# A change to a kernel

A Trainium2 kernel in raw Bass. Each change is traced through the code before it is run; then its result is given, and at the end why.

## The kernel

This version passes the check below. Parts that the changes do not touch are left out, as marked.

~~~python
from contextlib import ExitStack
import concourse.bass as bass
from concourse import mybir
import numpy as np
F32 = mybir.dt.float32
BF16 = mybir.dt.bfloat16
U32 = mybir.dt.uint32
I32 = mybir.dt.int32
ALU = mybir.AluOpType
ACT = mybir.ActivationFunctionType
AX = mybir.AxisListType
P = 128
BATCH, SEQ = 4, 512
TILES = SEQ // P
# ... lines 15 to 17 left out
AH, AD = 16, 8
# ... lines 19 to 29 left out
DEPTH, LH, LD, WIN = 6, 16, 64, 32
PAIRS = LH // 2
INNER = LH * LD
# ... lines 33 to 53 left out
def build(nc, I, out):
    with ExitStack() as ctx:
        def sb(name, shape, dt=F32):
            return ctx.enter_context(nc.sbuf_tensor(name, shape, dt))
        def sem(name):
            return ctx.enter_context(nc.semaphore(name))
        bank = ctx.enter_context(nc.psum_tensor("bank", [P, 8, 512], F32))
# ... lines 61 to 67 left out
        rotC = sb("rotC", [P, TILES, 2 * LD])
        rotS = sb("rotS", [P, TILES, 2 * LD])
        maskw = sb("maskw", [P, 2, P], BF16)
        maskr = sb("maskr", [P, 512], BF16)
        moe_c = sb("moe_c", [P, 3, NE])
        packed = sb("packed", [P, len(PACKED) * P])
        packed_low = sb("packed_low", [64, len(PACKED_LOW) * P])
        def pair(names, j, n=2):
            return names[:, j * P:(j + n) * P].rearrange("p (a d) -> p a d", d=P)
        wdq, wdkv = packed[:, 0:64], packed[:, 64:P]
        wkr, wo, wq1, wk1 = (pair(packed, j) for j in (1, 3, 5, 7))
        wv1 = packed[:, 9 * P:10 * P]
        wuq, wuk, wuv = (packed_low[:, j * P:(j + 1) * P] for j in range(3))
        wqr = pair(packed_low, 3)
        bias = sb("bias", [P, 16])
        wqk = sb("wqk", [P, 2 * INNER])
        wvt = sb("wvt", [P, PAIRS, P])
        wol = sb("wol", [P, PAIRS, P])
        mw = sb("mw", [P, PAIRS, 2, P])
        w1 = sb("w1", [P, 2 * FF])
        w2 = sb("w2", [P, 3, P])
        lb = sb("lb", [P, 10])
        qks = sb("qks", [P, 2, LD])
        rotCl = sb("rotCl", [P, TILES, 2 * LD])
        rotSl = sb("rotSl", [P, TILES, 2 * LD])
        xc = sb("xc", [P, SEQ])
        sqn = sb("sqn", [P, SEQ])
        xn = xc
        tick = sb("tick", [P, 1])
        eps = sb("eps", [P, 1])
        xs = sb("xs", [P, 2, WIN + SEQ])
        xf = sb("xf", [P, SEQ])
        kbuf = sb("kbuf", [P, 7 * SEQ])
        kw = kbuf[:, 0:2 * PAIRS * (WIN + P)].rearrange("p (b c t) -> p b c t", b=2, c=PAIRS)
        qT = sb("qT", [P, 2, PAIRS, P])
        pxs = sb("pxs", [P, 2, PAIRS, 2, 2 * P])
        xnat = sb("xnat", [P, 2, 2, P])
        pflat = pxs[:, :, :, :, :].rearrange("p a c r t -> p (a c r t)")
        oTl = pflat[:, 0:4096].rearrange("p (a t) -> p a t", t=SEQ)
        vbuf = pflat[:, 4096:8192]
# ... lines 108 to 113 stand in the diff
        gates = sb("gates", [P, 3, SEQ])
        rstd = gates[:, 2, :]
        hT = sb("hT", [P, 3, SEQ])
        rstd_l = hT[:, 0, :]
        cq, ckv = hT[0:64, 0, :], hT[0:64, 1, :]
        tA, tB = gates[:, 0, :], gates[:, 1, :]
        qf, kf = gates[:, 2, :], hT[:, 2, :]
        parts_of = [v.bitcast(BF16).rearrange("p (a t) -> p a t", t=SEQ)
                    for v in (big[:, 0, 0:3 * SEQ], sc[:, 0:2, :].rearrange("p a t -> p (a t)")[:, 0:3 * SEQ])]
        nmp = big[:, 1, 0:512].rearrange("p (q c) -> p q c", c=P)
        nm, nmr = (big[:, 1, c:c + 64].rearrange("p (q h) -> p q h", h=AH) for c in (512, 576))
        nmb = big[:, 1, 640:672].bitcast(BF16).rearrange("p (q h) -> p q h", h=AH)
        nmT = big[:, 1, 768:1024].bitcast(BF16)
        tC = big[:, 1, 1024:1536]
        pT = big[:, 2:4, :].rearrange("p b (g t) -> p b g t", g=HG)
        qrow, krow = (pflat[:, 4096 * j:4096 * (j + 1)].bitcast(BF16) for j in range(2))
        qst, kst = (v.rearrange("p (n a t) -> p n a t", n=2, t=SEQ) for v in (qrow, krow))
        va = [mw[:, :, :, :].rearrange("p c r t -> p (c r t)").rearrange("p (c h e) -> p c h e", c=TILES, h=AH),
              qT[:, :, :, :].rearrange("p b c t -> p (b c t)").rearrange("p (c h e) -> p c h e", c=TILES, h=AH)]
        sA, sB, sC = sc[:, 2, 0:512], sc[:, 2, 512:1024], big[:, 1, 1536:2048]
        xc_of = [xc[:, :], rotCl[:, :, :].rearrange("p a t -> p (a t)")]
        sq_of = [sqn[:, :], rotSl[:, :, :].rearrange("p a t -> p (a t)")]
        oU = sc[:, 0:2, :].rearrange("p a (b t) -> p (a b) t", b=2)
        rinv = small[:, 0:2, :].rearrange("p a b -> p (a b)")
        on = sc[:, 3, 0:512].rearrange("p (b t) -> p b t", b=4)
        oT = sc[:, 3, 512:1024]
        ones = rotC[:, 0, :]
        xtok = sc[:, 0:2, :].rearrange("p a (b d) -> p (a b) d", d=P)
        idx = qks[:, :, 0:NT].bitcast(U32)
        rt = big[:, 1:3, :].rearrange("p a (b t) -> p (a b) t", t=256)
        rs = small
        RING = 4
        slots = [wqk[:, 0:1024], wqk[:, 1024:2048], wvt[:, :, :].rearrange("p a d -> p (a d)"), wol[:, :, :].rearrange("p a d -> p (a d)")]
        ew1 = [v[:, 0:512] for v in slots]
        ew2 = [v[:, 512:1024].rearrange("p (f d) -> p f d", f=4) for v in slots]
        xd = oTl[0:HC, :, :].rearrange("p a (b d) -> p (a b) d", d=P)
# ... lines 150 to 155 left out
        part_rows = nc.dram_tensor("part_rows", (BATCH, 2, 3, 2, AD, PAIRS_A * SEQ), BF16, kind="Internal").ap()
# ... lines 157 to 188 left out
        l_tab, l_xs, l_qk, l_raw, l_sq, l_ss, l_nr = (
            sem(n) for n in ("l_tab", "l_xs", "l_qk", "l_raw", "l_sq", "l_ss", "l_nr"))
        l_chr, l_chn, l_ln, l_gs = sem("l_chr"), sem("l_chn"), sem("l_ln"), sem("l_gs")
        l_rb, l_ra, l_aq, l_ak, l_yq, l_yk = (sem(n) for n in ("l_rb", "l_ra", "l_aq", "l_ak", "l_yq", "l_yk"))
# ... lines 193 to 207 left out
        def raws(i):
            return big[:, i % 2, :]
        def nrm(i):
            return small[:, 2 + i % 2, :]
        def rden(i):
            return small[:, 6, (i % 2) * LH:(i % 2 + 1) * LH]
# ... lines 214 to 227 left out
        def settle(eng):
            eng.sem_inc(settled, 1)
        def ln_mean_of(pe, src, b0):
            pe.matmul(bank[:, b0, :], mean_w[:, :], src, start=True, stop=True).then_inc(ln_mean, 1)
# ... lines 232 to 234 left out
        def ln_centre(dve, k, src, b0):
            dve.wait_ge(ln_mean, k + 1)
            dve.tensor_tensor(xc[:, :], src, bank[:, b0, :], ALU.subtract).then_inc(ln_c, 1)
# ... lines 238 to 240 left out
        def ln_squares(act, k):
            act.wait_ge(ln_c, k + 1)
            act.activation(sqn[:, :], xc[:, :], ACT.Square).then_inc(ln_sq, 1)
        def ln_inverse_root(act, k, dst, src):
            act.activation(dst, src, ACT.Ln, bias=eps[:, 0:1]).then_inc(ln_i, 1)
# ... lines 246 to 289 left out
        def norm_all_scalar(act, base):
            for b in range(BATCH):
                act.wait_ge(ln_c, base + b + 1)
                act.activation(squares_all[:, b, :], zT[:, b, :], ACT.Square).then_inc(ln_sq, 1)
# ... lines 294 to 326 left out
        def _(sp):
            sp.dma_start(ident[:, :], I["c_ident"]).then_inc(ld_x, 16)
            sp.dma_start(big[:, 0, :].rearrange("p (a d) -> p a d", d=P), xrows).then_inc(ld_x, 16)
            for dst, src in const_loads + weight_loads:
                sp.dma_start(dst, src).then_inc(ld_c, 16)
# ... lines 332 to 335 left out
            def load_layer(l, first):
                if not first:
                    sp.wait_ge(l_tab, l * 3)
                    settle(sp)
                for j, name in enumerate(("L0_ffn_q_scale", "L0_ffn_k_scale")):
                    sp.dma_start(qks[:, j, :], I[name][l, :].rearrange("(o d) -> o d", o=1).broadcast_to([P, LD])).then_inc(ld_s, 16)
                if not first:
                    sp.wait_ge(l_mm, l * 2)
                    settle(sp)
                sp.dma_start(wvt[:, :, :], I["wv_layers_t"][l, :, :].rearrange("(a p) d -> p a d", p=P)).then_inc(ld_w, 16)
                sp.dma_start(wol[:, :, :], I["L0_ffn_Wo"][l, :, :].rearrange("(a p) d -> p a d", p=P)).then_inc(ld_w, 16)
                if not first:
                    sp.wait_ge(l_qk, l * (2 * TILES * BATCH))
                    settle(sp)
                sp.dma_start(wqk[:, 0:INNER], I["L0_ffn_Wqkv"][l, :, 0:INNER]).then_inc(ld_q, 16)
                sp.dma_start(wqk[:, INNER:], I["L0_ffn_Wqkv"][l, :, INNER:2 * INNER]).then_inc(ld_k, 16)
                if not first:
                    sp.wait_ge(step_done, l * BATCH + LAYER0 + 1)
                    settle(sp)
# ... lines 355 to 370 left out
            def load_stacks(a, b, half):
# ... lines 372 to 376 left out
                for which in (1, 0):
                    for r in range(2):
                        for row, first, count, copies in GROUPS[which]:
                            src = part_rows[b, which, first:first + count, r, :, c:c + w]
                            if copies > 1:
                                src = src.broadcast_to([copies, AD, w])
                            o, at = 64 * r + row, (b % 2) * PAIRS_A * SEQ + c
                            sp.dma_start((qrow, krow)[which][o:o + AD * count * copies, at:at + w], src).then_inc(a_stk[b % 2][half], 16)
# ... lines 385 to 428 left out
        def _(pool):
            pool.memset(pflat, 0.0).then_inc(zeros_set, 1)
            pool.memset(xs[:, 0, 0:WIN + 1], 0.0).then_inc(init, 1)
            pool.memset(xs[:, 1, 0:WIN + 1], 0.0).then_inc(init, 1)
            pool.memset(eps[:, :], EPS).then_inc(init, 1)
            pool.memset(xf[:, 0:1], 0.0).then_inc(init, 1)
            pool.memset(three_halves, 1.5).then_inc(init, 1)
            def clear():
                pool.memset(nmp, 0.0).then_inc(a_clr, 1)
                for j in range(2):
                    pool.memset(va[j][:, :, :, AD + 1:], 0.0).then_inc(a_clr, 1)
                    pool.memset(va[j][:, :, :, AD:AD + 1], 1.0).then_inc(a_clr, 1)
            chp = Chain(pool, a_chp, 0)
            def values(a, b):
                n = a * BATCH + b
                pool.wait_ge(a_raw[a], (ORDER.index(b) + 1) * NEV[a])
                if b >= 2:
                    pool.wait_ge(a_pv, (n - 1) * UNITS)
                pool.tensor_copy(va[b % 2][:, :, :, 0:AD], zT[:, b, :].rearrange("p (c h d) -> p c h d", c=TILES, h=AH)).then_inc(a_vc, 1)
            def attention(a):
                pool.wait_ge(a_clr, 5 * a + 5)
                rope(pool, chp, a, 0, 1, (sA, sB, sC))
                values(a, 0)
                for b in ORDER[1:]:
                    rope(pool, chp, a, b, 0, (sA, sB, sC))
                    rope(pool, chp, a, b, 1, (sA, sB, sC))
                    if b == 1:
                        values(a, 1)
                values(a, 2)
                values(a, 3)
            clear()
            attention(0)
            pool.wait_ge(step_done, LAYER0 + 1)
            pool.memset(kflat, 0.0).then_inc(zeros_set, 1)
            def turn_swapped(T, i):
                pool.wait_ge(l_raw, 2 * T + 2)
# ... lines 465 to 471 stand in the diff
                pool.tensor_tensor(r4[:, :, :, 0:h], q4[:, :, :, h:], tab[:, :, :, 0:h], ALU.mult).then_inc(l_rb, 1)
                pool.tensor_tensor(r4[:, :, :, h:], q4[:, :, :, 0:h], tab[:, :, :, h:], ALU.mult).then_inc(l_rb, 1)
            def inverse_root(T, i):
                pool.wait_ge(l_gs, T + 1)
                settle(pool)
                ch = Chain(pool, l_chn, T * 3)
                y, s, u = nrm(i), small[:, 0, :], small[:, 4, :]
                ch.link(pool.tensor_tensor(u, y, y, ALU.mult))
                ch.link(pool.tensor_tensor(u, u, s, ALU.mult))
# ... lines 481 to 487 stand in the diff
                pool.wait_ge(l_rd, T + 1)
                p3 = probs(i).rearrange("p (h j) -> p h j", j=64)
                pool.tensor_tensor(p3, p3, rden(i).unsqueeze(2).broadcast_to([P, LH, 64]), ALU.mult).then_inc(l_pn, 1)
            def slot(it, l, b, i, ahead):
                T = it * TILES + i
                if i < TILES - 1:
                    pool.wait_ge(l_kd, T + 1)
                    settle(pool)
                    pool.tensor_copy(kw[:, (i + 1) % 2, :, 0:WIN], kw[:, i % 2, :, P:P + WIN]).then_inc(l_kh, 1)
# ... lines 497 to 508 stand in the diff
            add_keys(0, 0)
            turn_swapped(1, 1)
            layer_slots(pool, slot)
            pool.wait_ge(step_done, ATT1 + 1)
            pool.memset(pflat, 0.0).then_inc(zeros_set, 1)
            pool.memset(ones, 1.0).then_inc(zeros_set, 1)
            clear()
            attention(1)
            pool.wait_ge(m_zero, 5 * 16)
            pool.wait_ge(m_idx, 2)
            pool.wait_ge(m_tkc, 4)
            for i in range(NT):
                pool.indirect_dma_start(disp, bass.IndirectOffsetOnAxis(ap=idx[:, 0, i:i + 1], axis=0),
                                        xtok[:, i, :], None).then_inc(m_sc, 16)
            pool.wait_ge(m_sc, 16 * NT)
            pool.dma_start(xd, disp[0:SLOTS, :].rearrange("(a p) d -> p a d", p=HC)).then_inc(m_xd, 16)
            for e in range(NE):
                pool.wait_ge(m_yc, e + 1)
                pool.dma_start(yrow[e * CAP:(e + 1) * CAP, :].rearrange("(c p) d -> p c d", p=HC),
                               yo[:, e % 2, :, :]).then_inc(m_yo[e % 2], 16)
            for j in range(2):
                pool.wait_ge(m_yo[j], 16 * NE // 2)
            for i in range(NT):
                pool.indirect_dma_start(gat[:, i, :], None, yrow,
                                        bass.IndirectOffsetOnAxis(ap=idx[:, 1, i:i + 1], axis=0)).then_inc(m_g, 16)
        @block.tensor
        def _(pe):
            pe.wait_ge(ld_x, 32)
            xin = big[:, 0, :].rearrange("p (a d) -> p a d", d=P)
            for b in range(BATCH):
                for c in range(TILES):
                    t = pe.transpose(bank[:, b, c * P:(c + 1) * P], xin[:, b * TILES + c, :], ident[:, :])
                t.then_inc(x_tr, 1)
            pe.wait_ge(ld_c, LOADED)
            pe.wait_ge(x_in, BATCH)
# ... lines 544 to 554 left out
            def project_in(a, b, e):
                pos = ORDER.index(b)
                n = pos * NEV[a] + e
                w, src, dst, shift = projections(a, b)[e]
# ... lines 559 to 564 left out
                if shift is not None:
                    m = pe.matmul(bank[0:w.shape[1], n % 4, :], w, src, start=True, stop=True)
                else:
                    for c in range(TILES):
                        m = pe.matmul(bank[:, n % 4, c * P:(c + 1) * P], src[:, c * P:(c + 1) * P], w, start=True, stop=True)
# ... lines 570 to 676 left out
                turn_maxima(a, b, 1)
            def attention(a):
                pe.wait_ge(step_done, (ATT1 if a else 0) + 1)
                for b in range(2):
                    mean_in(a, b)
                    variance_in(a, b)
                for b in range(2):
                    for e in range(NEV[a]):
                        project_in(a, b, e)
                first_maxima(a)
                pe.wait_ge(a_raw[a], BATCH * NEV[a])
                pe.wait_ge(a_one, 64 * (a + 1))
                for b in range(BATCH):
                    begin_round(a, b)
                    round_of(a, b)
                for qt in range(TILES):
                    turn_back(a, BATCH - 1, qt, qt)
                turn_out(a, BATCH - 1, 4)
                project_back(a, BATCH - 1, 5)
            attention(0)
            norm_all_tensor(pe, SEED)
            def project(it, l, b, i, half):
                T = it * TILES + i
                if i == 0 and half == 0:
                    pe.wait_ge(l_xs, 2 * it + 2)
                if i == 0 and b == 0:
                    pe.wait_ge((ld_q, ld_k)[half], 16 * l + 16)
                if half == 0 and not (isinstance(T, int) and T < 2):
                    pe.wait_ge(l_qe, T - 1)
                if half == 1 and not (isinstance(T, int) and T < 2):
                    pe.wait_ge(l_kd, T - 1)
                for c in range(2):
                    m = pe.matmul(bank[:, 2 - 2 * half + c, :], xs[:, b % 2, WIN + i * P:WIN + (i + 1) * P],
                                  wqk[:, (2 * half + c) * 512:(2 * half + c + 1) * 512], start=True, stop=True)
                m.then_inc(l_qk, 1)
# ... lines 712 to 717 stand in the diff
                for c in range(PAIRS):
                    t = pe.transpose(bank[:, c // 4, (c % 4) * P:(c % 4 + 1) * P],
                                     raws(i)[:, INNER + c * P:INNER + (c + 1) * P], ident[:, :])
                t.then_inc(l_tk, 1)
# ... lines 722 to 727 stand in the diff
                    pe.wait_ge(l_mw, 2 * l + 1)
                if b == 1 and i == 0:
                    pe.wait_ge(l_mw, 2 * l + 2)
                pe.wait_ge(l_yq, T + 1)
                for c in range(PAIRS):
                    t = pe.transpose(bank[:, 2 + c // 4, (c % 4) * P:(c % 4 + 1) * P], raws(i)[:, c * P:(c + 1) * P], ident[:, :])
                t.then_inc(l_tq, 1)
            def scores(T, it, i):
                if not (isinstance(T, int) and T == 0):
                    pe.wait_ge(l_xe, T)
                for a in range(2):
                    pe.matmul(bank[:, 4 + a, :], maskw[:, min(i, 1), :], maskr[:, :], start=True, stop=False,
                              skip_group_check=True)
                pe.wait_ge(l_qe, T + 1)
                pe.wait_ge(l_kd, T + 1)
                if i >= 1:
                    pe.wait_ge(l_kh, it * (TILES - 1) + i)
                settle(pe)
                for c in range(PAIRS):
                    for r in range(2):
                        for w in range(4):
                            m = pe.matmul(bank[32 * w:32 * w + 32, 4 + r, c * 64:(c + 1) * 64],
                                          qT[64 * r:64 * r + 64, i % 2, c, w * WIN:(w + 1) * WIN],
                                          kw[64 * r:64 * r + 64, i % 2, c, w * WIN:(w + 2) * WIN], start=False, stop=True,
                                          tile_position=(64 * r, 32 * w), skip_group_check=True)
                m.then_inc(l_s, 1)
            def turn_windows(T, b, i):
                if isinstance(T, int) and T == 0:
                    pe.wait_ge(l_e, 1)
                else:
                    pe.wait_ge(l_pc, 2 * T - 1)
                for half in range(2):
                    s = i * P + half * WIN
                    t = pe.transpose(bank[:, 4, half * P:(half + 1) * P], xs[:, b % 2, s:s + P], ident[:, :])
                t.then_inc(l_xt, 1)
            def weigh(T, i):
                p4 = sc[:, 2, :].rearrange("p (h v t) -> p h v t", h=LH, v=2)
# ... lines 765 to 778 left out
            def weights(l, half):
                if half == 0:
                    pe.wait_ge(ld_w, 32 * l + 32)
                    settle(pe)
# ... lines 783 to 828 left out
            def mixing(it, l, b, i, j):
# ... lines 830 to 832 left out
                    pe.wait_ge(l_pc, 8 * it)
                if i == 1 or i == 2:
                    mix(l, b, 1, 2 * (i - 1) + j)
                if i == 3 and j == 0:
                    pe.wait_ge(l_pc, 8 * it + 4)
                    pe.wait_ge(l_mw, 2 * l + 1)
                    if not (isinstance(it, int) and it == 0):
                        pe.wait_ge(l_res, it)
                if i == 3:
                    mix(l, b, 0, j)
            def slot(it, l, b, i, ahead):
                T = it * TILES + i
                first, second = isinstance(it, int) and it == 0, isinstance(it, int) and it == 1
                mixes = not first or i == 3
                feeds = not (first or second) or (second and i == 3)
                fed = it - (1 if i == 3 else 2)
                fl = l - (1 if (b < (1 if i == 3 else 2)) else 0)
                turn_keys(T, i, ahead)
                turn_queries(T, l, b, i)
                if feeds:
                    feed(fed, fl, i, 0)
                if mixes:
                    mixing(it, l, b, i, 0)
                if feeds:
                    feed(fed, fl, i, 1)
                scores(T, it, i)
                if ahead >= 2:
                    k = i + 2
                    for half in range(2):
                        project(it + k // TILES, l + (1 if b == BATCH - 1 and k >= TILES else 0), (b + k // TILES) % BATCH, k % TILES, half)
                if feeds:
                    feed(fed, fl, i, 2)
                if mixes:
                    mixing(it, l, b, i, 1)
                if not (first and i == 0):
                    pe.wait_ge(l_pt, T)
# ... lines 869 to 874 stand in the diff
                    weigh(T - 1, i + 3)
                if feeds:
                    feed(fed, fl, i, 3)
                turn_windows(T, b, i)
                if b == 0 and i >= 2:
                    pe.wait_ge(l_pc, 2 * T)
                    weights(l, i - 2)
            pe.wait_ge(zeros_set, 2)
            pe.wait_ge(step_done, LAYER0 + 1)
            for T in range(2):
# ... lines 885 to 890 stand in the diff
            pe.wait_ge(l_xe, N)
            pe.wait_ge(l_pt, N)
            pe.wait_ge(l_pc, 2 * N - 2)
            settle(pe)
            weigh(N - 1, 3)
            for i in range(3):
                for point in range(4):
                    feed(LAST - 1, DEPTH - 1, i, point)
                    if point in (0, 2):
                        mixing(LAST + 1, DEPTH - 1, 0, i, point // 2)
            for i in (3, 0, 1, 2):
                for point in range(4):
                    feed(LAST, DEPTH - 1, i, point)
            pe.wait_ge(x_sum, BATCH)
            attention(1)
            norm_all_tensor(pe, MOE0)
            pe.wait_ge(step_done, MOE0 + BATCH + 1)
            zf = zT[:, :, :].rearrange("p b t -> p (b t)")
            for i in range(NT):
                m = pe.matmul(bank[:, 2, i * NE:(i + 1) * NE], zf[:, i * P:(i + 1) * P], gw, start=True, stop=True)
            m.then_inc(m_lg, 1)
            for i in range(NT):
                t = pe.transpose(bank[:, 3 + i // 4, (i % 4) * P:(i % 4 + 1) * P], zf[:, i * P:(i + 1) * P], ident[:, :])
            t.then_inc(m_tk, 1)
            pe.wait_ge(m_oh, 1)
            pe.wait_ge(zeros_set, 4)
            pe.matmul(bank[:, 7, 0:256], upper[:, :], rt[:, 3, :], start=True, stop=True)
            pe.matmul(bank[:, 0, 0:256], ones, rt[:, 3, :], start=True, stop=True).then_inc(m_cum, 1)
            pe.wait_ge(m_idx, 2)
            pe.wait_ge(m_tkc, 4)
            pe.wait_ge(m_xd, 16)
            def bring(e):
                if e >= 2:
                    pe.wait_ge(m_dc, e - 1)
                for c in range(2):
                    t = pe.transpose(bank[:, e % 2, c * HC:(c + 1) * HC], xd[:, 2 * e + c, :], ident[0:HC, 0:HC])
# ... lines 927 to 959 left out
        def _(act):
            def squares_in(a, b):
                pos = ORDER.index(b)
                act.wait_ge(ln_c, (ATT1 if a else 0) + pos + 1)
                act.activation(sq_of[pos % 2], xc_of[pos % 2], ACT.Square).then_inc(ln_sq, 1)
# ... lines 965 to 1025 left out
                        take_turned(a, b - 1, 7)
                    if b + 1 < BATCH and u == 10:
                        take_maxima(a, b + 1, 0)
            def attention(a):
                act.wait_ge(step_done, (ATT1 if a else 0) + 1)
                if a == 1:
                    act.wait_ge(x_sum, BATCH)
                for b in range(2):
                    squares_in(a, b)
                    root_in(a, b)
                for b in range(2):
                    for e in range(NEV[a]):
                        evict(a, b, e)
                squares_in(a, 3)
                root_in(a, 3)
                for e in range(NEV[a]):
                    evict(a, 3, e)
                squares_in(a, 2)
                root_in(a, 2)
                take_maxima(a, 0, 0)
                for e in range(NEV[a]):
                    evict(a, 2, e)
                for b in range(BATCH):
                    round_of(a, b)
                take_out(a, BATCH - 1, HG - 1)
                take_turned(a, BATCH - 1, 4)
            act.preload_act_table_set("natural_log_exp_and_others")
            for b in range(BATCH):
                act.wait_ge(x_tr, b + 1)
                act.activation(xT[:, b, :], bank[:, b, :], ACT.Copy).then_inc(x_in, 1)
            act.wait_ge(ld_c, LOADED)
            act.wait_ge(init, 5)
            attention(0)
            norm_all_scalar(act, SEED)
            def shifted(it, b):
                act.activation(xs[0:64, b % 2, WIN:], zT[0:64, b, :], ACT.Copy).then_inc(l_xs, 1)
# ... lines 1062 to 1075 stand in the diff
                act.activation(small[:, 4, :], small[:, 0, :], ACT.Ln, scale=-2.0).then_inc(l_ln, 1)
                act.wait_ge(l_ln, T + 1)
                settle(act)
                act.activation(nrm(i), small[:, 4, :], ACT.Exp, scale=-0.5).then_inc(l_gs, 1)
            def keys(T, i):
                act.wait_ge(l_tk, T + 1)
                settle(act)
                act.activation(kw[:, i % 2, :, WIN:], bank[:, 0:2, :].rearrange("p a (c t) -> p (a c) t", t=P), ACT.Copy).then_inc(l_kd, 1)
            def queries(T, i):
                act.wait_ge(l_tq, T + 1)
                act.activation(qT[:, i % 2, :, :], bank[:, 2:4, :].rearrange("p a (c t) -> p (a c) t", t=P), ACT.Copy).then_inc(l_qe, 1)
            def exponentials(T, i):
                act.wait_ge(l_e, T + 1)
                act.activation(probs(i), probs(i), ACT.Exp, scale=8.0).then_inc(l_p, 1)
            def weighed(T, it, i, half):
                if half == 0 and i % 2 == 0 and not (isinstance(it, int) and it == 0):
                    act.wait_ge(l_m, 2 * it - 1 + i // 2)
                act.wait_ge(l_px, 2 * T + half + 1)
                settle(act)
                t = (i % 2) * P + half * 64
                act.activation(pxs[:, i // 2, :, :, t:t + 64].rearrange("p c r (w t) -> p w (c r) t", w=2),
                               bank[:, 4 - 2 * half:6 - 2 * half, :].rearrange("p w (h t) -> p w h t", t=WIN), ACT.Copy).then_inc(l_pc, 1)
            def windows(T, i):
                act.wait_ge(l_xt, T + 1)
                act.activation(xnat[:, i % 2, :, :], bank[:, 4, 0:2 * P].rearrange("p (w d) -> p w d", d=P), ACT.Copy).then_inc(l_xe, 1)
            def shift_ffn(j, b):
                act.wait_ge(l_res, j + 1)
                if not (isinstance(j, int) and j == 0):
                    act.wait_ge(f_hd, 3 * j)
                settle(act)
                act.activation(xf[0:64, :], zT[0:64, b, :], ACT.Copy).then_inc(l_xf, 1)
                act.activation(xf[64:P, 1:], zT[64:P, b, 0:SEQ - 1], ACT.Copy).then_inc(l_xf, 1)
            def layer_root(j):
                act.wait_ge(ln_var, LAYER0 + j + 1)
                ln_inverse_root(act, LAYER0 + j, rstd_l, bank[:, 7, :])
            def gate(j, n):
# ... lines 1112 to 1114 left out
            def gelus(j):
                act.wait_ge(f_g, 3 * j + 3)
                settle(act)
# ... lines 1118 to 1124 left out
            def slot(it, l, b, i, ahead):
                T = it * TILES + i
                first, second = isinstance(it, int) and it == 0, isinstance(it, int) and it == 1
# ... lines 1128 to 1130 left out
                if ahead >= 1:
# ... lines 1132 to 1139 left out
                if ahead >= 2:
# ... lines 1141 to 1144 left out
                if ahead >= 2:
# ... lines 1146 to 1154 left out
                if i == 0 and not (isinstance(it, int) and it == LAST):
                    if first or second or (isinstance(it, int) and it == 2):
# ... lines 1157 to 1160 left out
                    settle(act)
# ... lines 1162 to 1206 left out
        def _(dve):
# ... lines 1208 to 1245 left out
            def divide(a, b, qt, o):
# ... lines 1247 to 1254 left out
                dve.tensor_tensor(on[:, qt, :].rearrange("p (j g d) -> p j g d", g=4, d=AD), o4[:, :, :, 0:AD],
                                  r3.unsqueeze(3).broadcast_to([P, HG, 4, AD]), ALU.mult).then_inc(a_on, 1)
# ... lines 1257 to 1279 left out
                            split_maxima(a, b + 1, 0)
                    if b >= 1 and u < TILES:
                        divide(a, b - 1, u, 7)
                    if b >= 1 and u == 6:
                        residual_of(a, b - 1, 7)
                if b + 1 < BATCH:
                    split_maxima(a, b + 1, 1)
            def attention(a):
                dve.wait_ge(step_done, (ATT1 if a else 0) + 1)
                dve.wait_ge(a_clr, 5 * a + 5)
                for b in range(2):
                    centre_in(a, b)
                for b in range(2):
                    scale_in(a, b)
                rope(dve, chd, a, 0, 0, (tA, tB, tC))
                first_maxima(a)
                for b in range(BATCH):
                    round_of(a, b)
                for qt in range(TILES):
                    divide(a, BATCH - 1, qt, qt)
                residual_of(a, BATCH - 1, 5)
            dve.wait_ge(ld_c, LOADED)
            dve.wait_ge(x_in, BATCH)
            dve.tensor_copy(maskw[:, :, :].rearrange("p a t -> p (a t)"), mask_f[:, 0:256]).then_inc(masks_set, 1)
            dve.tensor_copy(maskr[:, :], mask_f[:, 256:768]).then_inc(masks_set, 1)
            dve.wait_ge(init, 5)
            dve.wait_ge(masks_set, 2)
            dve.memset(tick[:, :], 0.0).then_inc(step_done, 1)
            attention(0)
            norm_all_vector(dve, SEED)
            ss, u_mx, u_den = small[:, 0, :], small[:, 1, 0:LH], small[:, 5, 0:LH]
            def square_sums(T, i):
                ch = Chain(dve, l_chr, T)
                dve.wait_ge(l_sq, T + 1)
                if not (isinstance(T, int) and T == 0):
                    dve.wait_ge(l_nr, T)
# ... lines 1316 to 1328 stand in the diff
                    dve.wait_ge(l_nr, T + 1)
                    dve.wait_ge(l_aq, T + 1)
                else:
                    dve.wait_ge(l_ak, T + 1)
                r3 = raws(i)[:, half * INNER:(half + 1) * INNER].rearrange("p (h d) -> p h d", d=LD)
                dve.tensor_tensor(r3, r3, nrm(i)[:, half * LH:(half + 1) * LH].unsqueeze(2).broadcast_to([P, LH, LD]),
                                  ALU.mult).then_inc((l_yq, l_yk)[half], 1)
            def softmax(T, i):
                dve.wait_ge(l_s, T + 1)
                s3 = bank[:, 4:6, :].rearrange("p a (h j) -> p (a h) j", j=64)
                dve.tensor_reduce(u_mx, s3, AX.X, ALU.max).then_inc(l_mx, 1)
                dve.wait_ge(l_mx, T + 1)
                if not (isinstance(T, int) and T < 2):
                    dve.wait_ge(l_pt, T - 1)
                settle(dve)
                dve.tensor_tensor(probs(i).rearrange("p (h j) -> p h j", j=64), s3,
                                  u_mx.unsqueeze(2).broadcast_to([P, LH, 64]), ALU.subtract).then_inc(l_e, 1)
            def sums(T, i):
                dve.wait_ge(l_p, T + 1)
                dve.tensor_reduce(u_den, probs(i).rearrange("p (h j) -> p h j", j=64), AX.X, ALU.add).then_inc(l_dn, 1)
                dve.wait_ge(l_dn, T + 1)
                if not (isinstance(T, int) and T < 2):
                    dve.wait_ge(l_pn, T - 1)
                settle(dve)
                dve.reciprocal(rden(i), u_den).then_inc(l_rd, 1)
            def turn_probs(T, i):
                if not (isinstance(T, int) and T == 0):
                    dve.wait_ge(l_px, 2 * T)
                dve.wait_ge(l_pn, T + 1)
                settle(dve)
                dve.transpose(sc[:, 2, :], probs(i)).then_inc(l_pt, 1)
            def tables(l):
                dve.wait_ge(ld_s, 32 * l + 32)
                h = LD // 2
                qk2 = qks[:, :, :]
                dve.tensor_tensor(rotCl[:, :, :].rearrange("p c (a d) -> p c a d", a=2), rotC[:, :, :].rearrange("p c (a d) -> p c a d", a=2),
                                  qk2.unsqueeze(1).broadcast_to([P, TILES, 2, LD]), ALU.mult).then_inc(l_tab, 1)
                for lo in range(2):
                    o, s = (slice(0, h), slice(h, LD)) if lo == 0 else (slice(h, LD), slice(0, h))
                    last = dve.tensor_tensor(rotSl[:, :, :].rearrange("p c (a d) -> p c a d", a=2)[:, :, :, o],
                                             rotS[:, :, :].rearrange("p c (a d) -> p c a d", a=2)[:, :, :, o],
                                             qk2[:, :, s].unsqueeze(1).broadcast_to([P, TILES, 2, h]), ALU.mult)
                    last.then_inc(l_tab, 1)
                dve.wait_ge(l_tab, 3 * l + 3)
                settle(dve)
            def residual(j, b):
                dve.wait_ge(l_m, 2 * j + 2)
                dve.tensor_tensor(zT[:, b, :], bank[:, 6, :], zT[:, b, :], ALU.add).then_inc(l_res, 1)
            def centre(j):
                dve.wait_ge(l_xf, 2 * j + 2)
                ln_centre(dve, LAYER0 + j, xf[:, :], 7)
            def scale_norm(j, l):
                dve.wait_ge(ln_r, LAYER0 + j + 1)
                dve.tensor_tensor(sqn[:, :], xc[:, :], rstd_l, ALU.mult).then_inc(ln_out, 1)
                dve.wait_ge(ln_out, LAYER0 + j + 1)
                dve.wait_ge(ld_f, LDF * l + LDF)
                settle(dve)
                dve.tensor_scalar(xn[:, :], sqn[:, :], lb[:, 0:1], lb[:, 1:2], ALU.mult, ALU.add).then_inc(l_fn, 1)
            def hidden(j, n):
                m = FCH[n][1]
                dve.wait_ge(f_h, 6 * j + n + 4)
                dve.wait_ge(f_ge, 2 * j + (1, 1, 2)[n])
                dve.scalar_tensor_tensor(out=hT[0:m, n, :], in0=bank[0:m, 7, :], scalar=lb[0:m, 3 + n:4 + n],
                                         in1=gates[0:m, n, :], op0=ALU.add, op1=ALU.mult).then_inc(f_hd, 1)
            def ffn_end(j, b):
                dve.wait_ge(f_y, j + 1)
                dve.scalar_tensor_tensor(out=zT[:, b, :], in0=bank[:, 7, :], scalar=lb[:, 2:3],
                                         in1=zT[:, b, :], op0=ALU.add, op1=ALU.add).then_inc(step_done, 1)
            def slot(it, l, b, i, ahead):
                T = it * TILES + i
                first, second = isinstance(it, int) and it == 0, isinstance(it, int) and it == 1
                feeds = not (first or second)
                more = not (isinstance(l, int) and l == DEPTH - 1)
                if ahead >= 1:
                    square_sums(T + 1, (i + 1) % 2)
# ... lines 1404 to 1420 stand in the diff
                if ahead >= 1:
                    scaled(T + 1, (i + 1) % 2, 1)
                if i == 1 and feeds:
                    hidden(it - 2, 0)
                    hidden(it - 2, 1)
                if i == 2 and feeds:
                    ffn_end(it - 2, (b - 2) % BATCH)
                if i == 2 and not first:
# ... lines 1429 to 1436 stand in the diff
            layer_slots(dve, slot)
            turn_probs(DEPTH * BATCH * TILES - 1, 1)
            scale_norm(LAST - 1, DEPTH - 1)
            for n in range(3):
                hidden(LAST - 1, n)
            ffn_end(LAST - 1, BATCH - 2)
            residual(LAST, BATCH - 1)
            centre(LAST)
            scale_norm(LAST, DEPTH - 1)
            for n in range(3):
                hidden(LAST, n)
            ffn_end(LAST, BATCH - 1)
            with dve.Fori(0, BATCH) as b:
                dve.wait_ge(step_done, ATT1 + 1)
                dve.tensor_tensor(xT[:, b, :], xT[:, b, :], zT[:, b, :], ALU.add).then_inc(x_sum, 1)
            dve.wait_ge(x_sum, BATCH)
            attention(1)
            norm_all_vector(dve, MOE0)
            def g3(j):
                return rt[:, j, :].rearrange("p (i e) -> p i e", e=NE)
            def bc(v):
                return v.unsqueeze(2).broadcast_to([P, NT, NE])
            def per_e(j):
                return moe_c[:, j, :].unsqueeze(1).broadcast_to([P, NT, NE])
            mxl, mxv, sume, prob, s1, r1, keep, wgt = (rs[:, j, 0:NT] for j in range(8))
            ch = Chain(dve, m_ch, 0)
            dve.wait_ge(m_lg, 1)
            lg = bank[:, 2, 0:256].rearrange("p (i e) -> p i e", e=NE)
            ch.link(dve.tensor_reduce(mxl, lg, AX.X, ALU.max))
            dve.tensor_tensor(g3(0), lg, bc(mxl), ALU.subtract).then_inc(m_sh, 1)
            dve.wait_ge(m_sh, 1)
            ch.link(dve.scalar_tensor_tensor(out=g3(2), in0=g3(0), scalar=0.0, in1=per_e(0), op0=ALU.is_equal, op1=ALU.mult))
            ch.link(dve.tensor_reduce(mxv, g3(2), AX.X, ALU.max))
            dve.tensor_tensor(g3(3), g3(2), bc(mxv), ALU.is_equal).then_inc(m_oh, 1)
            dve.wait_ge(m_ex, 1)
# ... lines 1472 to 1508 left out
def constants():
# ... lines 1510 to 1528 left out
    half = np.arange(0, LD, 2, dtype=f)
    inv_freq = (f(1.0) / f(10000.0) ** (half / f(LD))).astype(f)
    fr = (pos[:, None] * inv_freq[None, :]).astype(f).astype(np.float64)
    base = ((half + f(0.4 * LD)) / f(1.4 * LD)).astype(f)
# ... lines 1533 to 1535 left out
    for t, sign in ((np.cos(fr), (1, 1)), (np.sin(fr), (-1, 1))):
# ... lines 1537 to 1539 left out
        tabs.append(np.concatenate(full, 1).reshape(TILES, P, 2 * LD).transpose(1, 0, 2).astype(f))
# ... lines 1541 to 1557 left out
def kernel(**inputs):
# ... lines 1559 to 1573 left out
    a["wv_layers_t"] = np.ascontiguousarray(a["L0_ffn_Wqkv"][:, :, 2 * INNER:].transpose(0, 2, 1))
# ... lines 1575 to 1592 left out
~~~

## The check

Each version is built for the chip and then run in the instruction-level simulator with its race detector on. The run must end, and the outputs must be finite and agree with the reference within bounds. A version can fail by a data race, a semaphore race, a deadlock, NaN or inf, wrong values, a read of memory that it has not written, or a refusal by the build. The simulator fills memory that was never written with NaN and refuses most reads of bytes that still belong to an earlier tile.

## Change 1, to the kernel above

~~~diff
--- before.py
+++ after.py
@@ -108,6 +108,7 @@
         v2 = vbuf[:, :].rearrange("p (b w t) -> p b w t", b=2, w=4)
         big = sb("big", [P, 4, 2048])
         rotB, sq = big[:, 2, :], big[:, 3, :]
+        rw = sb("rw", [P, 2048])
         sc = sb("sc", [P, 4, 1024])
         mask_f = sc[:, 0, 0:768]
         small = sb("small", [P, 8, 32])
@@ -465,7 +466,7 @@
                 if not (isinstance(T, int) and T == 0):
                     pool.wait_ge(l_aq, T)
                     pool.wait_ge(l_ak, T)
-                q4 = raws(i).rearrange("p (a h d) -> p a h d", a=2, h=LH)
+                q4 = rw[:, :].rearrange("p (a h d) -> p a h d", a=2, h=LH)
                 r4 = rotB.rearrange("p (a h d) -> p a h d", a=2, h=LH)
                 tab = rotSl[:, i, :].rearrange("p (a d) -> p a d", a=2).unsqueeze(2).broadcast_to([P, 2, LH, LD])
                 h = LD // 2
@@ -481,7 +482,7 @@
                 ch.link(pool.tensor_tensor(u, u, three_halves.broadcast_to([P, 2 * LH]), ALU.add))
                 pool.tensor_tensor(y, y, u, ALU.mult).then_inc(l_nr, 1)
             def add_keys(T, i):
-                pool.wait_ge(l_ra, T + 1)
+                pool.wait_ge(l_ra, 2 * T + 2)
                 pool.wait_ge(l_rb, 2 * T + 2)
                 pool.tensor_tensor(raws(i)[:, INNER:], raws(i)[:, INNER:], rotB[:, INNER:], ALU.add).then_inc(l_ak, 1)
             def normalise(T, i):
@@ -497,12 +498,12 @@
                 if ahead >= 1:
                     inverse_root(T + 1, (i + 1) % 2)
                     add_keys(T + 1, (i + 1) % 2)
+                normalise(T, i)
                 if ahead >= 2:
                     if b == BATCH - 1 and i == 2:
                         pool.wait_ge(l_tab, 3 * l + 6)
                         settle(pool)
                     turn_swapped(T + 2, (i + 2) % TILES)
-                normalise(T, i)
             pool.wait_ge(l_tab, 3)
             turn_swapped(0, 0)
             inverse_root(0, 0)
@@ -712,6 +713,7 @@
             def turn_keys(T, i, ahead):
                 if ahead >= 1:
                     pe.wait_ge(l_raw, 2 * T + 4)
+                    pe.wait_ge(l_ra, 2 * T + 4)
                 else:
                     pe.wait_ge(l_kd, T)
                 pe.wait_ge(l_yk, T + 1)
@@ -722,6 +724,7 @@
             def turn_queries(T, l, b, i):
                 if isinstance(T, int) and T < 2:
                     pe.wait_ge(l_raw, 2 * T + 3)
+                    pe.wait_ge(l_ra, 2 * T + 3)
                 else:
                     pe.wait_ge(l_pc, 2 * T - 2)
                 if b == 0 and i == 3:
@@ -869,6 +872,7 @@
                     pe.wait_ge(l_e, T + 1)
                     if ahead >= 2:
                         pe.wait_ge(l_raw, 2 * T + 5)
+                        pe.wait_ge(l_ra, 2 * T + 5)
                     else:
                         pe.wait_ge(l_qe, T + 1)
                     settle(pe)
@@ -885,6 +889,7 @@
                 for half in range(2):
                     if T == 1:
                         pe.wait_ge(l_raw, 1 + half)
+                        pe.wait_ge(l_ra, 1 + half)
                     project(0, 0, 0, T, half)
             layer_slots(pe, slot)
             N = DEPTH * BATCH * TILES
@@ -1062,14 +1067,17 @@
                 act.activation(xs[64:P, b % 2, WIN + 1:], zT[64:P, b, 0:SEQ - 1], ACT.Copy).then_inc(l_xs, 1)
             def take(T, i, half):
                 act.wait_ge(l_qk, 2 * T + half + 1)
-                act.activation(raws(i)[:, half * INNER:(half + 1) * INNER],
+                if half == 0 and not (isinstance(T, int) and T == 0):
+                    act.wait_ge(l_rb, 2 * T)
+                    settle(act)
+                act.activation(rw[:, half * INNER:(half + 1) * INNER],
                                bank[:, 2 - 2 * half:4 - 2 * half, :].rearrange("p a t -> p (a t)"), ACT.Copy).then_inc(l_raw, 1)
             def squares(T, i):
                 act.wait_ge(l_raw, 2 * T + 2)
                 if not (isinstance(T, int) and T == 0):
                     act.wait_ge(l_ss, T)
                 settle(act)
-                act.activation(sq, raws(i), ACT.Square).then_inc(l_sq, 1)
+                act.activation(sq, rw[:, :], ACT.Square).then_inc(l_sq, 1)
             def guess(T, i):
                 act.wait_ge(l_ss, T + 1)
                 settle(act)
@@ -1316,13 +1324,16 @@
                 settle(dve)
                 ch.link(dve.tensor_reduce(ss, sq.rearrange("p (h d) -> p h d", d=LD), AX.X, ALU.add))
                 dve.tensor_scalar(ss, ss, 1e-24, -0.5, ALU.max, ALU.mult).then_inc(l_ss, 1)
-            def turn_plain(T, i):
-                dve.wait_ge(l_rb, 2 * T + 2)
-                r4 = raws(i).rearrange("p (a h d) -> p a h d", a=2, h=LH)
-                dve.tensor_tensor(r4, r4, rotCl[:, i % TILES, :].rearrange("p (a d) -> p a d", a=2).unsqueeze(2).broadcast_to([P, 2, LH, LD]),
+            def turn_plain(T, i, half):
+                dve.wait_ge(l_qk, 2 * T + half + 1)
+                src = bank[:, 2 - 2 * half:4 - 2 * half, :].rearrange("p a (h d) -> p (a h) d", d=LD)
+                tab = rotCl[:, i, half * LD:(half + 1) * LD].unsqueeze(1).broadcast_to([P, LH, LD])
+                dve.tensor_tensor(raws(i)[:, half * INNER:(half + 1) * INNER].rearrange("p (h d) -> p h d", d=LD), src, tab,
                                   ALU.mult).then_inc(l_ra, 1)
             def add_queries(T, i):
-                dve.wait_ge(l_ra, T + 1)
+                dve.wait_ge(l_ra, 2 * T + 1)
+                dve.wait_ge(l_rb, 2 * T + 2)
+                settle(dve)
                 dve.tensor_tensor(raws(i)[:, 0:INNER], raws(i)[:, 0:INNER], rotB[:, 0:INNER], ALU.add).then_inc(l_aq, 1)
             def scaled(T, i, half):
                 if half == 0:
@@ -1404,17 +1415,20 @@
                 if not (first and i == 0):
                     turn_probs(T - 1, (i - 1) % 2)
                 if ahead >= 1:
-                    turn_plain(T + 1, (i + 1) % TILES)
                     add_queries(T + 1, (i + 1) % 2)
                 if b == BATCH - 1 and i == 2 and more:
                     tables(l + 1)
                 if i == 2 and feeds:
                     hidden(it - 2, 2)
                 softmax(T, i)
+                if ahead >= 2:
+                    turn_plain(T + 2, (i + 2) % TILES, 0)
                 if i == 0 and feeds:
                     scale_norm(it - 2, l - (1 if b < 2 else 0))
                 if ahead >= 1:
                     scaled(T + 1, (i + 1) % 2, 0)
+                if ahead >= 2:
+                    turn_plain(T + 2, (i + 2) % TILES, 1)
                 if i == 3 and not first:
                     centre(it - 1)
                 sums(T, i)
@@ -1429,8 +1443,10 @@
                     residual(it - 1, (b - 1) % BATCH)
             dve.wait_ge(step_done, LAYER0 + 1)
             tables(0)
+            for T in range(2):
+                for half in range(2):
+                    turn_plain(T, T, half)
             square_sums(0, 0)
-            turn_plain(0, 0)
             add_queries(0, 0)
             scaled(0, 0, 0)
             scaled(0, 0, 1)
~~~

### Trace

1. The hunks, in order.
- New SBUF tensor `rw` [128, 2048] fp32.
- Pool `turn_swapped`: `q4` reads `rw` instead of `raws(i)`.
- Pool `add_keys`: `l_ra` wait goes from T+1 to 2T+2.
- Pool `slot`: `normalise` moves ahead of `turn_swapped(T+2)`.
- PE `turn_keys`, `turn_queries`, the wait before `weigh`, and the prologue: each `l_raw` wait gets a twin `l_ra` wait of equal value.
- ACT `take`: writes `rw`; half 0 waits `l_rb >= 2T`. `squares` reads `rw`.
- DVE `turn_plain(T, i, half)`: waits `l_qk`, reads PSUM `bank[:, 2-2*half:4-2*half]`, writes `raws(i)`, one `l_ra` increment per half.
- DVE `add_queries`: `l_ra >= 2T+1`, new `l_rb >= 2T+2`.
- DVE `slot` and prologue: `turn_plain` moves to T+2, after `softmax` and after `scaled(.., 0)`; four calls in the prologue.

2. Does `rw` fit? It adds 2048 × 4 = 8192 bytes per partition. Printed tensors, in bytes: rotC 2048, rotS 2048, maskw 512, maskr 1024, wqk 8192, wvt 4096, wol 4096, mw 8192, w2 1536, qks 512, rotCl 2048, rotSl 2048, xc 2048, sqn 2048, xs 4352, xf 2048, kbuf 14336, qT 8192, pxs 32768, xnat 2048, big 32768, sc 16384, small 1024, gates 6144, hT 6144. Sum: 166,656. With `rw`: 174,848. The sizes of `xT`, `zT`, `packed`, `packed_low`, `w1`, `ident` and lines 61 to 67 are left out, so the total cannot be formed. The Trainium skill, page "SBUF — State Buffer", gives about 208 KiB usable, which leaves 38,144 bytes for the unseen tensors. This stays open.

3. Are the new operands legal? `turn_plain` has one PSUM input `src` [128, 16, 64] and one SBUF input `tab`, broadcast to [128, 16, 64]; the output is SBUF fp32 of the same shape. `(a h)` merges two contiguous banks of 8 heads each, the form `softmax` uses on `bank[:, 4:6, :]`. One tensor input from PSUM is within the VectorE rule. Pool reads `rw`, which is SBUF. Half 0 pairs `rotCl[:, i, 0:64]` with banks 2-3, where `project` puts `wqk[:, 0:1024]`, the queries: the same pairing as the old `a` axis. The arithmetic is unchanged.

4. Who reads the projection banks now? `project(.., half)` writes `bank[:, 2 - 2 * half + c, :]` and ends with `m.then_inc(l_qk, 1)`.
- ACT `take`: `act.wait_ge(l_qk, 2 * T + half + 1)`, then a Copy from `bank[:, 2 - 2 * half:4 - 2 * half, :]`.
- DVE `turn_plain`: `dve.wait_ge(l_qk, 2 * T + half + 1)`, then a multiply from the same slice.
Both are released by the same increment. T=0, half 0: `l_qk` reaches 1, ACT reads banks 2-3 on all 128 partitions, DVE reads banks 2-3 on all 128 partitions. Half 1: `l_qk` = 2, banks 0-1, both again.

5. Does any line order these two reads? On DVE, before `turn_plain(0, 0, 0)` stand `wait_ge(step_done, LAYER0 + 1)` and `tables(0)`, which waits `ld_s` and `l_tab`. Neither counts `l_raw`, the semaphore `take` increments. The old `dve.wait_ge(l_rb, 2 * T + 2)` carried that order through Pool (`l_raw >= 2T+2` in `turn_swapped`), and it has been removed. On ACT, `take(0, 0, 0)` skips the new `l_rb` wait because T is 0, and no printed ACT line waits `l_ra`. For T=1, `l_rb >= 2` ties ACT to Pool's `turn_swapped(0)`, which has no DVE wait at T=0. The ACT call sites of `take` are left out, but they are unchanged and stem from a version in which `l_ra` followed `take`. The Trainium skill, page "PSUM — Partial Sum Buffer", states that two engines on one bank and quadrant at once raise `PSUM_COLLISION`, a ScalarE read against a VectorE read included. The two reads are unordered on every schedule: a PSUM bank conflict at T=0.

6. Middle and last trips. In DVE slot T=5, `turn_plain(7, 3, 0)` waits `l_qk >= 15`; `take(7, .., 0)` waits `l_qk >= 15` and `l_rb >= 14`. `l_rb` = 14 follows Pool's `l_aq >= 6`, that is `add_queries(5)` from DVE slot 4, earlier than `turn_plain(7)`. Last tile, T = 6·4·4 − 1 = 95: both wait `l_qk >= 191`. The conflict repeats on each tile.

7. Do the semaphore counts agree? `l_ra` now rises 2 per tile, in order of T. The prologue brings it to 4. `add_queries(0)` needs 1, `add_keys(0)` needs 2, `turn_keys(0)` needs 4, `turn_queries(0)` needs 3, `turn_queries(1)` needs 5, which DVE slot 0 gives after `softmax(0)`. At T=94, `turn_keys` needs 192 = 2 × 96, the final value. All are reachable.

8. Deadlock in the prologue? PE: project(0,0), project(0,1), wait `l_raw >= 1`, `l_ra >= 1`, project(1,0), wait 2 and 2, project(1,1). DVE supplies `l_ra` 1 and 2 from `l_qk` 1 and 2 alone. `take(1, .., 0)` waits `l_rb >= 2`; Pool's first `turn_swapped(0, 0)` needs only `l_tab >= 3` and `l_raw >= 2`. In slot 1, PE waits `l_ra >= 7` before `weigh(0)`; DVE's `turn_plain(3, 3, 0)` follows `softmax(1)` and needs `l_qk >= 7`, which PE issues earlier in that slot. No cycle appears in the printed lines.

9. Is the single `rw` safe against its readers? `take(T, half 0)` waits `l_rb >= 2T`, both Pool multiplies of tile T−1; half 1 follows behind that wait on the same queue. The other reader is `squares(T−1)` on ACT itself. Whether a wait on `l_sq` or `l_ss` lies between it and `take(T)` depends on ACT lines left out. A second race is possible here, not before T=1.

10. Is `raws(i)` free when `turn_plain(T+2)` overwrites slot T % 2? Its last readers are the PE transposes of tile T. `softmax(T)` waits `l_s >= T+1`; `scores(T)` waited `l_qe >= T+1` and `l_kd >= T+1`, which ACT gives after `l_tq` and `l_tk`. Closed by `dve.wait_ge(l_s, T + 1)`. In the prologue `big[:, 0:2]` is written after `step_done >= LAYER0 + 1`.

11. `rotCl` and the layer change. At b=3, i=2, `tables(l + 1)` runs before `turn_plain(T+2, 0, ..)`, the first tile of the next layer, so the right table is used. The last old-table read, tile (3,3), half 1, was issued in slot i=1; `sums` waits `l_dn` on a later DVE instruction, and `add_queries(T+1)` waits only its half 0 count. No fault is established.

12. Pool reorder: `normalise(T)` waits `l_rd >= T+1` from DVE `sums(T)`, which follows `scaled(T+1, 0)` needing `l_nr >= T+2`; `inverse_root(T+1)` precedes `normalise`. `turn_plain(T+2, .., 1)` needs only PE. That chain resolves.

13. Weighing. The space total of step 2 cannot be formed; a refusal would come first but is not shown. The ACT and DVE reads of banks 2-3 at T=0 share one release and have no order on any schedule, and they come before the possible `rw` race of step 9. The forecast is a data race, reported as a PSUM bank conflict between `take` and `turn_plain`.

Verdict before the run: it fails with a data race (chance of passing: 10 in 100).

### Result

The version failed with a data race.

~~~text
PsumBankConflict: PSUM bank conflict (core 0): Activation READ(bank) and the earlier DVE READ(bank) both use PSUM bank 2, partitions 0-31, and nothing orders them: the earlier instruction is DVE instruction #372 and engine Activation is only synchronized with DVE instructions through #368.
Prior Instruction I-13403 : DVE TensorTensor wait:S[l_qk]>=1 out=[dt.float32@big_set:[[8192, 128], [1, 1024]]] in=[dt.float32@bank_set+1024:[[4096, 128], [1, 1024]], dt.float32@rotCl_set:[[512, 128], [0, 16], [1, 64]]] op=AluOpType.mult  update:S[l_ra]++1
Current Instruction I-10516 : ACT Activation wait:S[l_qk]>=1 out=[dt.float32@rw_set:[[2048, 128], [1, 1024]]] in=[dt.float32@bank_set+1024:[[4096, 128], [1, 1024]], 0, 1, 0] func=ActivationFunctionType.Copy  update:S[l_raw]++1
~~~

## Trying a fix

Step 5 found this fault. The message's DVE #372 is `turn_plain(0, 0, 0)`, its ACT instruction `take(0, 0, 0)`; both wait `l_qk` at 1 and read bank 2. A repair must order the readers on every tile. DVE can wait `l_raw`; the prologue's tile 1 then goes last. Step 9's `rw` gap likewise gets `l_sq`.

~~~diff
--- before.py
+++ after.py
@@ -1070,4 +1070,5 @@
                 if half == 0 and not (isinstance(T, int) and T == 0):
                     act.wait_ge(l_rb, 2 * T)
+                    act.wait_ge(l_sq, T)
                     settle(act)
                 act.activation(rw[:, half * INNER:(half + 1) * INNER],
@@ -1326,5 +1327,5 @@
                 dve.tensor_scalar(ss, ss, 1e-24, -0.5, ALU.max, ALU.mult).then_inc(l_ss, 1)
             def turn_plain(T, i, half):
-                dve.wait_ge(l_qk, 2 * T + half + 1)
+                dve.wait_ge(l_raw, 2 * T + half + 1)
                 src = bank[:, 2 - 2 * half:4 - 2 * half, :].rearrange("p a (h d) -> p (a h) d", d=LD)
                 tab = rotCl[:, i, half * LD:(half + 1) * LD].unsqueeze(1).broadcast_to([P, LH, LD])
@@ -1444,11 +1445,12 @@
             dve.wait_ge(step_done, LAYER0 + 1)
             tables(0)
-            for T in range(2):
-                for half in range(2):
-                    turn_plain(T, T, half)
+            for half in range(2):
+                turn_plain(0, 0, half)
             square_sums(0, 0)
             add_queries(0, 0)
             scaled(0, 0, 0)
             scaled(0, 0, 1)
+            for half in range(2):
+                turn_plain(1, 1, half)
             layer_slots(dve, slot)
             turn_probs(DEPTH * BATCH * TILES - 1, 1)
~~~

Each `l_raw` count marks the end of the matching `take`, so the DVE read follows the ACT read, and PE already waits for both. All `l_ra` totals stay. The new risk is a cycle: an unprinted ACT call before `take(T + 2)` could need DVE work placed after `turn_plain(T + 2)`, or `squares(T - 1)` could stand after `take(T)`. The later prologue place is meant to avoid a cycle through `guess(0)`, should the left-out ACT lines hold one. No space is added, and a pass is more likely than not. Chance of passing: 68 in 100.

The patched version passed the check.

The run confirms that waiting for `l_raw` cures the conflict; the patched version was not run on a chip. It gives up DVE's start straight from `l_qk`, and tile 1's early place in the prologue. That move answers "a cycle through `guess(0)`", a guess at left-out ACT lines; no run shows it was needed. The `l_sq` wait was not tested alone either, so the `rw` hazard stays unproven. No other printed place needs mending.

## Why change 1 failed

The Trainium skill, page "PSUM — Partial Sum Buffer", decides the case: no two engines may access one bank and quadrant at once, and a ScalarE read against a VectorE read counts. On a chip, reads that overlap raise `PSUM_COLLISION`, status 1004, and mostly return wrong data. Before the change only `take` read the fresh projections from PSUM; `turn_plain` read `raws(i)` and `rotCl` in SBUF, behind `l_rb`.

The trace in hindsight. Steps 4 and 5 decided it, and both hold. Step 2's list of printed tensors is incomplete: it leaves out `bias`, `lb`, `tick` and `eps` (64 + 40 + 4 + 4 = 112 bytes), so the room left is at most 38,032 bytes, not 38,144; `moe_c`, whose `NE` is not printed, takes more. The sum of the sizes that step 2 lists recounts correctly. The result settles that `rw` fits, since the build ran. Step 9's `rw` doubt rested on left-out ACT lines; the patched version adds `act.wait_ge(l_sq, T)` there, but no run shows whether it was needed. Step 5 leaned on unseen `take` call sites, step 7's T=94 count on the unseen `ahead`. Step 6's repeat on every tile was not shown by the run, which stopped at T=0.

To carry over. When a change adds a second engine that reads or writes a PSUM bank, check that semaphores order its accesses against the other engine's in the same bank and quadrant. The order may be a direct wait on the other's completion or may run through a third engine, as the old `l_rb` wait did. A shared wait on the producer's semaphore alone leaves two reads of one bank and quadrant unordered.
